# A change to a kernel

A Trainium2 kernel in raw Bass. Each change is traced through the code before it is run; then its result is given, and at the end why.

## The inputs

From the reference program:

~~~python
kernel_name = 'mk_gnn_resnorm_d4_gnn_r32_36c5e9'
~~~

The reference program's inputs, by name, type and shape:

~~~text
x: float32 [3125, 16]
src: int32 [103125]
dst: int32 [103125]
edge_attr_16: float32 [103125, 16]
edge_attr_6: float32 [103125, 6]
L0_gnn_W_msg: float32 [16, 256]
L0_gnn_b_msg: float32 [256]
L0_gnn_W_attn: float32 [16, 256]
L0_gnn_b_attn: float32 [256]
L1_gnn_kW1: float32 [6, 128]
L1_gnn_kb1: float32 [128]
L1_gnn_kW2: float32 [128, 128]
L1_gnn_kb2: float32 [128]
L1_gnn_kW3: float32 [128, 256]
L1_gnn_kb3: float32 [256]
L1_gnn_root_W: float32 [4, 16, 16]
L1_gnn_root_b: float32 [4, 16]
L2_gnn_eps1: float32 []
L2_gnn_w1a: float32 [16, 16]
L2_gnn_b1a: float32 [16]
L2_gnn_w1b: float32 [16, 16]
L2_gnn_b1b: float32 [16]
L2_gnn_eps2: float32 []
L2_gnn_w2a: float32 [16, 16]
L2_gnn_b2a: float32 [16]
L2_gnn_w2b: float32 [16, 16]
L2_gnn_b2b: float32 [16]
L3_gnn_W1: float32 [6, 64]
L3_gnn_b1: float32 [64]
L3_gnn_W2: float32 [64, 256]
L3_gnn_b2: float32 [256]
L3_gnn_bias: float32 [16]
L3_gnn_gamma: float32 [16]
L3_gnn_beta: float32 [16]
~~~

## The kernel

This version passes the check below. Parts that the changes do not touch are left out, as marked.

~~~python
import concourse.bass as bass
from concourse import mybir
from contextlib import ExitStack
N = 3125
E = 103125
F = 16
P = 128
HI = -(-N // P)
NF = HI * F
NPAD = HI * P
CH = 512
TPC = CH // P
C = 4 * (-(-E // (4 * CH)))
T = C * TPC
EP = C * CH
W = F * F
HALF = W // 2
KD = 128
EH = 64
D16, D6 = 16, 6
DEPTH = 4
LN_EPS = 1e-5
# ... lines 23 to 33 stand in the diff
            if c >= lag:
                stage(c - lag, (c - lag) % 4, (c - lag) // 4)
    with eng.Fori(0, (C - lead) // 4) as i:
        for j in range(4):
            for stage, lag in stages:
                at = lead + j - lag
                stage(i * 4 + at, at % 4, i + at // 4)
    for c in range(C, C + max(lag for _, lag in stages)):
        for stage, lag in stages:
            if c - lag < C:
                stage(c - lag, (c - lag) % 4, (c - lag) // 4)
def turn(b, r):
# ... lines 46 to 60 stand in the diff
        def sb(name, shape, dt=f32):
            return ctx.enter_context(nc.sbuf_tensor(name, shape, dt))
        def sem(name):
            return ctx.enter_context(nc.semaphore(name))
# ... lines 65 to 80 stand in the diff
        kw1_sb = sb("kw1_sb", [D6 + 1, KD])
        kw2_sb = sb("kw2_sb", [P, KD])
        kb2_sb = sb("kb2_sb", [P, 1])
        kw3_sb = sb("kw3_sb", [P, W])
        l3w1_sb = sb("l3w1_sb", [D6 + 1, EH])
# ... lines 86 to 88 left out
        xn = sb("xn", [P, CH])
        nodes = sb("nodes", [P, CH])
# ... lines 91 to 93 left out
        st = sb("st", [P, 6, HI])
        fs = sb("fs", [P, 4, F])
        inv_deg = sb("inv_deg", [P, HI])
        inv_deg1 = sb("inv_deg1", [P, HI])
# ... lines 98 to 113 stand in the diff
        e1 = [area(6), area(7)]
        dd = [area(8), area(9)]
        rel = [area(10), area(11)]
        aa, bb = [area(12), area(13)], [area(14), area(15)]
# ... lines 118 to 142 stand in the diff
        edges_loaded = sem("edges_loaded")
        consts_made = sem("consts_made")
        start_made = sem("start_made")
        start_stored = sem("start_stored")
        setup_chain = sem("setup_chain")
# ... lines 148 to 156 stand in the diff
        a_xe, a_x, a_xr = sem("a_xe_ready"), sem("a_x_ready"), sem("a_xr_ready")
        a_wa, a_wm = sem("a_wa_ready"), sem("a_wm_ready")
        a_e2, a_e1, a_m, a_u = sem("a_e2_ready"), sem("a_e1_ready"), sem("a_m_ready"), sem("a_u_ready")
        a_carry, a_d = sem("a_carry_ready"), sem("a_d_ready")
        a_rel, a_ab = sem("a_rel_ready"), sem("a_ab_ready")
        a_be, a_q = sem("a_be_ready"), sem("a_q_ready")
        a_t, a_rows = sem("a_transposed"), sem("a_rows_ready")
        a_end = sem("a_end_index_ready")
        a_sent = sems("a_sums_sent", 2)
        sums_loaded = sem("sums_loaded")
        m6_loaded = sems("m6_loaded", 2)
        n_h1ps, n_h1, n_h2ps, n_h2 = sem("n_h1ps"), sem("n_h1"), sem("n_h2ps"), sem("n_h2")
        n_stored = sems("n_h2_stored", 2)
        hb_loaded = sems("hb_loaded", 2)
# ... lines 171 to 177 stand in the diff
        act_in, act_out = sem("act_in"), sem("act_out")
        node_chain = sem("node_chain")
        nodes_ready = sem("nodes_ready")
        table_stored = sem("table_stored")
        out_stored = sem("out_stored")
        N_LOADS = 14
        block = ctx.enter_context(nc.Block())
# ... lines 185 to 191 stand in the diff
            sp.dma_start(kb2_sb[:, :], kb2).then_inc(loaded, 16)
            sp.dma_start(con[:, :], consts).then_inc(loaded, 16)
            sp.dma_start(kw3_sb[:, :], kw3).then_inc(loaded, 16)
            sp.dma_start(kb3_f, kb3.partition_broadcast(P)).then_inc(loaded, 16)
            sp.dma_start(wa_sb[:, :], w_attn).then_inc(loaded, 16)
            sp.dma_start(wm_sb[:, :], w_msg).then_inc(loaded, 16)
            sp.dma_start(l3w1_sb[:, :], l3w1).then_inc(loaded, 16)
# ... lines 199 to 201 left out
            sp.dma_start(eps_sb[:, :], eps).then_inc(loaded, 16)
            sp.wait_ge(consts_made, 1)
# ... lines 204 to 214 stand in the diff
                if started(c, 2):
                    sp.wait_ge(a_e1, c - 1)
                sp.dma_start(e16[q], ef16[:, bass.ds(c * CH, CH)]).then_inc(a_e16[q], 16)
# ... lines 218 to 224 left out
            for p in range(1, PHASES):
# ... lines 226 to 228 left out
                def load_m6(c, b, r, p=p):
# ... lines 230 to 232 left out
                    sp.dma_start(m6[q], ef6[:, bass.ds(c * CH, CH)]).then_inc(m6_loaded[q], 16)
                def store_h2(c, b, r):
                    sp.wait_ge(n_h2, c + 1)
                    sp.dma_start(h2_d[bass.ds(c, 1), :, :].rearrange("o p n -> (o p) n"), hb[b % 2]).then_inc(n_stored[b % 2], 16)
                def load_hidden(c, b, r, p=p):
# ... lines 238 to 251 stand in the diff
            sp.dma_start(out[(HI - 1) * P:N, :], nodes[0:N - (HI - 1) * P, (HI - 1) * F:NF]).then_inc(out_stored, 16)
# ... lines 253 to 273 stand in the diff
                            xg[:, b, k * F:(k + 1) * F], None, tables[p],
                            bass.IndirectOffsetOnAxis(ap=idx[:, b, k:k + 1], axis=0)).then_inc(xg_loaded[b], 16)
                def send_sums(c, b, r):
                    q = b % 2
                    if started(c, 2):
                        pool.wait_ge(a_sent[q], turn(b, r) * (16 * TPC))
                    pool.nop(nofuse=True)
                    g.tensor_copy(idx_end[:, q, :], end_row[:, bass.ds(c * TPC, TPC)]).then_inc(a_end, 1)
                    pool.wait_ge(a_end, c + 1)
                    pool.wait_ge(a_rows, c * TPC + TPC)
# ... lines 284 to 296 stand in the diff
            def expand(c, b, r):
                act.wait_ge(xg_loaded[b], (r + 1) * (16 * TPC))
# ... lines 299 to 320 left out
                s.activation(aa[q], rel[1], ACT.Exp, scale=-1.0).then_inc(a_ab, 1)
            def copy_rows(c, b, r):
# ... lines 323 to 331 stand in the diff
                nonlocal n_copy
                n_copy += 1
                act.wait_ge(zt_ready, n_copy)
                s.copy(zt_sb[:, :], ps_t).then_inc(zt_copied, 1)
            def fn(dst_ap, src_ap, func):
# ... lines 337 to 339 left out
                s.activation(dst_ap, src_ap, func).then_inc(act_out, 1)
            fn(st[:, 3, :], st[:, 2, :], ACT.Sqrt)
            def gelu1(c, b, r):
# ... lines 343 to 362 stand in the diff
            fn(st[:, 3, :], st[:, 2, :], ACT.Sqrt)
            act.wait_ge(nodes_ready, L3)
# ... lines 365 to 377 stand in the diff
                q = b % 2
# ... lines 379 to 381 left out
                for h in range(2):
                    for k in range(TPC):
                        last = te.transpose(ps_x[:, h * CH + k * P:h * CH + (k + 1) * P],
# ... lines 385 to 394 left out
                for h in range(2):
                    last = te.matmul(ps_wm[:, h * CH:(h + 1) * CH], wm_sb[:, h * HALF:(h + 1) * HALF], e16[q], start=True, stop=True)
                last.then_inc(a_wm, 1)
            def rows(c, b, r):
                pe.wait_ge(a_q, c + 1)
                for k in range(TPC):
                    if started(c, 1) or k >= 2:
                        pe.wait_ge(a_rows, c * TPC + k - 1)
                    for n, part in enumerate((ss[b % 2], qq[b % 2])):
                        for h in range(2):
                            last = te.transpose(ps_rows[k % 2][:, n * W + h * HALF:n * W + (h + 1) * HALF],
# ... lines 406 to 424 stand in the diff
                n_dense += 1
                pe.wait_ge(z_ready, n_dense)
                for q in range(4):
                    last = te.transpose(ps_t[:, q * P:(q + 1) * P], nodes[:, q * P:(q + 1) * P], ident)
                last.then_inc(zt_ready, 1)
                pe.wait_ge(zt_copied, n_dense)
                for q in range(4):
                    last = te.matmul(ps_o[:, q * P:(q + 1) * P], zt_sb[:, q * P:(q + 1) * P], nw[:, wi, :], start=True, stop=True)
# ... lines 433 to 444 stand in the diff
                        pe.wait_ge(n_h2, c)
                    te.matmul(ps_h2, kw2_sb[:, :], h1[b % 2], start=True, stop=True).then_inc(n_h2ps, 1)
                def weights(c, b, r, p=p):
# ... lines 448 to 451 left out
                    pe.wait_ge(w_free, c + (p - 1) * C + 1)
                    for k in range(TPC):
                        o = ps_w[b % 2][:, k * W:(k + 1) * W]
                        te.matmul(o, hb[b % 2][:, k * P:(k + 1) * P], kw3_sb[:, :], start=True, stop=False)
                        last = te.matmul(o, ones_rows[:, :], kb3_rows[:, :], start=False, stop=True)
# ... lines 457 to 465 stand in the diff
                    for k in range(TPC):
# ... lines 467 to 482 stand in the diff
                    dense(W_1A)
# ... lines 484 to 492 left out
        def _(dve):
# ... lines 494 to 496 left out
                def done(op, wait=True):
                    n[0] += 1
                    op.then_inc(chain, 1)
                    if wait:
                        dve.wait_ge(chain, base + n[0])
# ... lines 502 to 514 left out
            done(v.tensor_tensor(kb3_r, kb3_r, kb3_m, ALU.subtract))
            for row, part in ((0, kb3_h), (32, kb3_m), (64, kb3_r)):
# ... lines 517 to 534 stand in the diff
                dve.wait_ge(a_wa, c + 1)
# ... lines 536 to 538 left out
                v.tensor_tensor(e2, ps_wa, xr[q], ALU.mult).then_inc(a_e2, 1)
# ... lines 540 to 543 left out
                for h in range(2):
                    last = v.tensor_tensor_scan(mm[:, h, 1:CH + 1], neg[q], e2[:, h * CH:(h + 1) * CH],
# ... lines 546 to 557 left out
            def sums(c, b, r):
# ... lines 559 to 565 left out
                for dst_ap, src_ap in ((ss, bb[q]), (qq, be)):
                    for h in range(2):
                        at = slice(h * CH, (h + 1) * CH)
                        before = dst_ap[1 - q][:, (h + 1) * CH - 1:(h + 1) * CH] if started(c, 1) else 0.0
                        last = v.tensor_tensor_scan(dst_ap[q][:, at], aa[q][:, at], src_ap[:, at], before, ALU.mult, ALU.add)
# ... lines 571 to 576 left out
            def blocks(ap):
                return ap.rearrange("p (h f) -> p h f", f=F)
            def over_f(ap):
                return ap.unsqueeze(2).broadcast_to([P, HI, F])
# ... lines 581 to 587 stand in the diff
                dve.sem_inc(act_in, 1)
# ... lines 589 to 609 left out
            done(v.tensor_tensor(num, num, den, ALU.mult))
# ... lines 611 to 618 stand in the diff
                    for q in range(2):
# ... lines 620 to 657 stand in the diff
                    done(v.tensor_tensor(inv_deg[:, :], st[:, 1, :], inv_deg1[:, :], ALU.mult))
                if p < L2:
# ... lines 660 to 712 left out
def kernel(**inputs):
# ... lines 714 to 727 left out
    src = np.zeros(EP, np.int32)
    src[:E] = a['src']
    dst = np.full(EP, NPAD, np.int32)
    dst[:E] = a['dst']
    nxt = np.full(EP, -1, np.int32)
# ... lines 733 to 738 stand in the diff
        for q in range(P // F):
            node_w[q * F:(q + 1) * F, n, q * F:(q + 1) * F] = m
    rows = list(a['L1_gnn_root_b']) + [a[f'L2_gnn_{k}'] for k in ('b1a', 'b1b', 'b2a', 'b2b')] + \
        [a[f'L3_gnn_{k}'] for k in ('bias', 'gamma', 'beta')]
    node_b = np.ascontiguousarray(np.broadcast_to(np.stack(rows), (P, NBR, F)))
    eps = np.ascontiguousarray(np.broadcast_to(np.stack([a['L2_gnn_eps1'], a['L2_gnn_eps2']]), (P, 2)))
# ... lines 745 to 755 stand in the diff
        'kw1': with_bias(a['L1_gnn_kW1'], a['L1_gnn_kb1']),
        'kw2': a['L1_gnn_kW2'], 'kb2': a['L1_gnn_kb2'].reshape(KD, 1),
# ... lines 758 to 772 left out
~~~

## The check

Each version is built for the chip and then run in the instruction-level simulator with its race detector on. The run must end, and the outputs must be finite and agree with the reference within bounds. A version can fail by a data race, a semaphore race, a deadlock, NaN or inf, wrong values, a read of memory that it has not written, or a refusal by the build. The simulator fills memory that was never written with NaN and refuses most reads of bytes that still belong to an earlier tile.

## Change 1, to the kernel above

~~~diff
--- before.py
+++ after.py
@@ -23,11 +23,29 @@
 BN_EPS = 1e-5
 NEG = -3.0e38
 FAR = 1 << 20
+CB = C // 2
+LT = 2 * TPC
+SW = 2 * W + 1
+GROUP = 8
+NG = CH // (GROUP * F)
 PHASES = 1 + DEPTH + 2 + 1
 L0, L1, L2, L3 = 0, 1, 1 + DEPTH, 3 + DEPTH
 W_ROOT, W_1A, W_1B, W_2A, W_2B, NWM = 0, 4, 5, 6, 7, 8
 B_ROOT, B_1A, B_1B, B_2A, B_2B, B_BIAS, B_GAMMA, B_BETA, NBR = 0, 4, 5, 6, 7, 8, 9, 10, 11
-K_ID, K_IOTA, K_SEL, K_VALID, NK = 0, P, 2 * P, 2 * P + F, 2 * P + F + HI
+K_ID, K_IOTA, K_VALID, K_KEY, NK = 0, P, 2 * P, 2 * P + HI, 2 * P + HI + CH // (8 * F)
+def by_pe(p):
+    if p == L0:
+        return ()
+    return (1, 3) if p in (L2, L2 + 1) else (3,)
+def fetched(p, b):
+    return sum(C // 4 for q in range(p) if b not in by_pe(q))
+GB = [0] * PHASES
+KB = [[0, 0] for _ in range(PHASES)]
+for _p in range(1, PHASES):
+    GB[_p] = GB[_p - 1] + len(by_pe(_p - 1)) * (C // 4)
+    KB[_p] = [KB[_p - 1][_q] + (C // 4) * sum(_b // 2 == _q for _b in by_pe(_p - 1)) for _q in range(2)]
+def nth(bs, b, r):
+    return r * len(bs) + bs.index(b)
 def pipeline(eng, stages, lead=4):
     for c in range(lead):
         for stage, lag in stages:
@@ -46,15 +64,18 @@
     return r * 2 + b // 2
 def started(c, n):
     return not isinstance(c, int) or c >= n
-def gnn_resnorm(nc, x, src_t, dst_t, dst_next_t, dst_row, dst_prev_row, ef16, ef6, w_attn, w_msg,
+def gnn_resnorm(nc, x, src_t, dst_t, dst_next_t, dst_row, dst_prev_row, src_row, dst_last, dst_after, edge_no, ef16, ef6, w_attn, w_msg,
                 kw1, kw2, kb2, kw3, kb3, l3w1, l3w2, node_w, node_b, eps, consts, out):
-    f32, bf16, i32 = mybir.dt.float32, mybir.dt.bfloat16, mybir.dt.int32
+    f32, bf16, f16, i32 = mybir.dt.float32, mybir.dt.bfloat16, mybir.dt.float16, mybir.dt.int32
     ALU, ACT, X = mybir.AluOpType, mybir.ActivationFunctionType, mybir.AxisListType.X
     v, s, g, te = nc.vector, nc.scalar, nc.gpsimd, nc.tensor
     tables = [x] + [nc.dram_tensor(f"node_table_{p}", (NPAD, F), f32, kind="Internal").ap()
                     for p in range(1, PHASES)]
     start_d = nc.dram_tensor("start_mask", (EP,), f32, kind="Internal").ap()
-    sums_d = nc.dram_tensor("softmax_sums", (NPAD, 2 * W), f32, kind="Internal").ap()
+    sums_d = nc.dram_tensor("softmax_sums", (NPAD, SW), f32, kind="Internal").ap()
+    dst_d = nc.dram_tensor("dst_half", (EP,), f16, kind="Internal").ap()
+    key_d = nc.dram_tensor("src_key", (EP,), f16, kind="Internal").ap()
+    y_d = {w: nc.dram_tensor(f"tile_sums_{w}", (EP + 1, w), f32, kind="Internal").ap() for w in (F, F + 1)}
     h2_d = nc.dram_tensor("edge_hidden", (C, P, CH), f32, kind="Internal").ap()
     ctx = ExitStack()
     with ctx:
@@ -65,16 +86,16 @@
         def sems(name, n):
             return [sem(f"{name}_{k}") for k in range(n)]
         src_sb = sb("src_sb", [P, T], i32)
-        dlo = sb("dlo", [P, T])
-        dhi = sb("dhi", [P, T])
+        dcol = sb("dcol", [P, T])
         end_row = sb("end_row", [P, T], i32)
+        last_row = sb("last_row", [P, HI], i32)
         con = sb("con", [P, NK])
         ident, iota = con[:, K_ID:K_ID + P], con[:, K_IOTA:K_IOTA + P]
-        sel, valid = con[:, K_SEL:K_SEL + F], con[:, K_VALID:K_VALID + HI]
+        valid, key_of = con[:, K_VALID:K_VALID + HI], con[:, K_KEY:K_KEY + NG]
         nw = sb("nw", [P, NWM, P])
         nb = sb("nb", [P, NBR, F])
         eps_sb = sb("eps_sb", [P, 2])
-        zer = sb("zer", [P, CH])
+        zer = sb("zer", [P, SW])
         ones = sb("ones", [P, P])
         wa_sb = sb("wa_sb", [D16 + 1, W])
         wm_sb = sb("wm_sb", [D16 + 1, W])
@@ -98,16 +119,19 @@
         idx = sb("idx", [P, 4, TPC], i32)
         idx_end = sb("idx_end", [P, 2, TPC], i32)
         xg = sb("xg", [P, 4, TPC * F])
-        msg = sb("msg", [P, TPC, F])
+        msg = sb("msg", [P, 2, TPC, F + 1])
+        last_sb = sb("last_sb", [CB, 2, LT], i32)
         arena = sb("arena", [P, 30 * 2 * CH])
         def area(k, n=2 * CH):
             return arena[:, k * 2 * CH:k * 2 * CH + n]
         def halves(k, rows=P):
             return [arena[0:rows, k * 2 * CH + q * CH:k * 2 * CH + (q + 1) * CH] for q in range(2)]
-        dst_i, nxt_i, row_i, prv_i, tmp_i = (area(k, T).bitcast(i32) for k in range(5))
-        start, end_f = area(5, T), area(6, T)
-        kb3_f, kb3_r = area(7, W), area(8, W)
-        kb3_h, kb3_m = (area(k, W // 2).bitcast(bf16) for k in (9, 10))
+        dst_i, nxt_i, row_i, prv_i, tmp_i, src_i = (area(k, T).bitcast(i32) for k in range(6))
+        start, end_f = area(6, T), area(7, T)
+        drow_h = area(8, T // 2).bitcast(f16)
+        kb3_f, kb3_r = area(9, W), area(10, W)
+        kb3_h, kb3_m = (area(k, W // 2).bitcast(bf16) for k in (11, 12))
+        key_h = area(13, T // 2).bitcast(f16)
         e16, neg = halves(0, D16 + 1), halves(1)
         xr = [area(2), area(3)]
         e2, u = area(4), area(5)
@@ -118,25 +142,39 @@
         be = area(16)
         ss, qq = [area(17), area(18)], [area(19), area(20)]
         xe = [area(21), area(22)]
-        rows_sq = [[halves(23 + 2 * q + k // 2)[k % 2] for k in range(TPC)] for q in range(2)]
-        mm = arena[:, 27 * 2 * CH:27 * 2 * CH + 2 * (CH + 1)].rearrange("p (h n) -> p h n", h=2)
-        sq = arena[:, 0:HI * 2 * W].rearrange("p (h c) -> p h c", h=HI)
-        ohi = arena[:, 15 * 1024:15 * 1024 + T * HI // 2].bitcast(bf16).rearrange("p (t h) -> p t h", h=HI)
+        rows_sq = arena[:, 23 * 1024:23 * 1024 + 2 * TPC * SW].rearrange("p (q k c) -> p q k c", q=2, k=TPC)
+        mm = arena[:, 28 * 1024 - 512:28 * 1024 - 512 + 2 * (CH + 1)].rearrange("p (h n) -> p h n", h=2)
+        e_no = area(29, T)
+        sq = arena[:, 0:HI * SW].rearrange("p (h c) -> p h c", h=HI)
         hb = halves(0)
         prod = area(1)
         m6 = halves(2, D6 + 1)
         h1 = halves(3)
         h3 = halves(4, EH + 1)
-        oh = [halves(5)[q].rearrange("p (k n) -> p k n", k=TPC) for q in range(2)]
-        mv = [arena[:, (6 + 2 * q) * 1024:(6 + 2 * q) * 1024 + TPC * (NF + HI)].rearrange("p (k n) -> p k n", k=TPC)
-              for q in range(2)]
+        same = [h.rearrange("p (k n) -> p k n", k=TPC) for h in halves(5)]
+        drow = [area(k, CH).bitcast(f16) for k in (6, 7)]
+        keys = [arena[:, (8 + q) * 1024:(8 + q) * 1024 + CH // 2].bitcast(f16) for q in range(2)]
+        hot = area(10).bitcast(bf16).rearrange("p (g n) -> p g n", g=NG)
+        picked = area(11, CH)
+        ysum = [h[:, 0:TPC * (F + 1)] for h in halves(12)]
+        xs = [arena[:, 13 * 1024 + k * CH // 2:13 * 1024 + (k + 1) * CH // 2].bitcast(bf16) for k in range(3)]
+        xs_r = area(14, CH)
+        yg, agg = (h[:, 0:HI * (F + 1)] for h in halves(15))
+        lrow = arena[0:CB, 16 * 1024:16 * 1024 + LT * (F + 1)]
+        lmv = arena[0:CB, 17 * 1024:17 * 1024 + LT * HI * (F + 1)]
+        sel8 = arena[:, 21 * 1024:21 * 1024 + T * GROUP // 2].bitcast(bf16).rearrange("p (t h) -> p t h", h=GROUP)
+        l_lo = arena[0:CB, 25 * 1024:25 * 1024 + LT * P].rearrange("p (t n) -> p t n", t=LT)
+        l_hi = arena[0:CB, 26 * 1024:26 * 1024 + LT * HI].rearrange("p (t h) -> p t h", t=LT)
+        l_f = arena[0:CB, 26 * 1024 + 512:26 * 1024 + 512 + 4 * LT].rearrange("p (n t) -> p n t", n=4)
+        l_i = arena[0:CB, 26 * 1024 + 600:26 * 1024 + 600 + LT].bitcast(i32)
+        s_i, s_f = area(27, T).bitcast(i32), area(28, T)
         psum = ctx.enter_context(nc.psum_tensor("psum", [P, 8 * CH], f32))
         def bank(k, n=CH):
             return psum[:, k * CH:k * CH + n]
         ps_x, ps_wa, ps_wm = bank(0, 2 * CH), bank(2, 2 * CH), bank(4, 2 * CH)
         ps_rows = [bank(6), bank(7)]
         ps_w = [bank(0, 2 * CH), bank(2, 2 * CH)]
-        ps_h1, ps_h2 = [bank(4), bank(5)], bank(6)
+        ps_h1, ps_h2, ps_g, ps_y = bank(4), bank(5), bank(6), bank(7, TPC * (F + 1))
         ps_t, ps_o = bank(4), bank(5)
         ps_agg = bank(7)
         loaded = sem("loaded")
@@ -148,9 +186,15 @@
         setup_done = sem("setup_done")
         idx_ready = sem("idx_ready")
         xg_loaded = sems("xg_loaded", 4)
-        mv_ready = sem("mv_ready")
-        mv_free = sem("mv_free")
-        agg_ready = sem("agg_ready")
+        drow_loaded, key_loaded = sems("drow_loaded", 2), sems("key_loaded", 2)
+        xs_ready = sem("xs_ready")
+        hot_ready, picks_ready, picked_ready, pick_done = sem("hot_ready"), sem("picks_ready"), sem("picked_ready"), sem("pick_done")
+        msg_ready = sem("msg_ready")
+        y_ready, y_copied = sem("y_ready"), sem("y_copied")
+        y_stored = sems("y_stored", 2)
+        zero_rows_stored = sem("zero_rows_stored")
+        last_loaded, lmv_ready = sem("last_loaded"), sem("lmv_ready")
+        yg_loaded, agg_ready = sem("yg_loaded"), sem("agg_ready")
         sums_zeroed = sem("sums_zeroed")
         a_e16 = sems("a_e16_loaded", 2)
         a_neg = sems("a_neg_loaded", 2)
@@ -171,7 +215,6 @@
         h3ps_ready, h3_ready = sem("h3ps_ready"), sem("h3_ready")
         w_ready = sem("w_ready")
         w_free = sem("w_free")
-        m_sum = sem("message_ready")
         bias_rows = sem("bias_rows")
         z_ready, zt_ready, zt_copied, dense_ready = sem("z_ready"), sem("zt_ready"), sem("zt_copied"), sem("dense_ready")
         col_in, col_out = sem("col_in"), sem("col_out")
@@ -185,7 +228,8 @@
         @block.sync
         def _(sp):
             for dst_ap, src_ap in ((dst_i, dst_t), (nxt_i, dst_next_t), (row_i, dst_row),
-                                   (prv_i, dst_prev_row), (src_sb[:, :], src_t)):
+                                   (prv_i, dst_prev_row), (src_sb[:, :], src_t), (src_i, src_row),
+                                   (last_sb[:, 0, :], dst_last), (last_sb[:, 1, :], dst_after), (e_no, edge_no)):
                 sp.dma_start(dst_ap, src_ap).then_inc(edges_loaded, 16)
             sp.dma_start(kw1_sb[:, :], kw1).then_inc(loaded, 16)
             sp.dma_start(kw2_sb[:, :], kw2).then_inc(loaded, 16)
@@ -204,11 +248,14 @@
             sp.dma_start(xn[:, 0:(HI - 1) * F].rearrange("p (h f) -> p h f", f=F),
                          x[0:(HI - 1) * P, :].rearrange("(h p) f -> p h f", p=P)).then_inc(loaded, 16)
             sp.dma_start(xn[0:N - (HI - 1) * P, (HI - 1) * F:NF], x[(HI - 1) * P:N, :]).then_inc(loaded, 16)
-            sp.wait_ge(start_made, 1)
-            sp.dma_start(start_d.rearrange("(p t) -> p t", p=P), start).then_inc(start_stored, 16)
+            sp.wait_ge(start_made, 3)
+            for dst_ap, src_ap in ((start_d, start), (dst_d, drow_h), (key_d, key_h)):
+                sp.dma_start(dst_ap.rearrange("(p t) -> p t", p=P), src_ap).then_inc(start_stored, 16)
             sp.wait_ge(setup_chain, 2)
             sp.dma_start(sums_d.rearrange("(h p) c -> p h c", p=P),
-                         zer[:, :].unsqueeze(1).broadcast_to([P, HI, CH])).then_inc(sums_zeroed, 16)
+                         zer[:, :].unsqueeze(1).broadcast_to([P, HI, SW])).then_inc(sums_zeroed, 16)
+            for w in (F, F + 1):
+                sp.dma_start(y_d[w][EP:EP + 1, :], zer[0:1, 0:w]).then_inc(zero_rows_stored, 16)
             sp.wait_ge(setup_done, 1)
             def load_l0(c, b, r):
                 q = b % 2
@@ -238,14 +285,42 @@
                     sp.wait_ge(w_free, c + (p - 1) * C + 1)
                     sp.dma_start(hb[b % 2], h2_d[bass.ds(c, 1), :, :].rearrange("o p n -> (o p) n"))\
                       .then_inc(hb_loaded[b % 2], 16)
+                def load_rows(c, b, r, p=p):
+                    idx_c, q = c + (p - 1) * C, b // 2
+                    if b % 2 == 0:
+                        if started(c, 4):
+                            sp.wait_ge(msg_ready, idx_c - 2)
+                            sp.nop(nofuse=True)
+                        sp.dma_start(drow[q], dst_d[bass.ds(c * CH, 2 * CH)].partition_broadcast(P)).then_inc(drow_loaded[q], 16)
+                    if b in by_pe(p):
+                        if started(c, 4):
+                            sp.wait_ge(hot_ready, nth(by_pe(p), b, r) + GB[p] + 1 - len(by_pe(p)))
+                            sp.nop(nofuse=True)
+                        sp.dma_start(keys[q], key_d[bass.ds(c * CH, CH)].partition_broadcast(P)).then_inc(key_loaded[q], 16)
+                def store_y(c, b, r, p=p):
+                    sp.wait_ge(y_copied, c + (p - 1) * C + 1)
+                    w = F + 1 if p == 1 else F
+                    sp.dma_start(y_d[w][bass.ds(c * CH, CH), :].rearrange("(p k) f -> p (k f)", k=TPC),
+                                 ysum[b % 2][:, 0:TPC * w]).then_inc(y_stored[b % 2], 16)
                 if p == 1:
-                    pipeline(sp, [(load_m6, 0), (store_h2, 3)])
+                    stages = [(load_m6, 0), (load_rows, 0), (store_h2, 3), (store_y, 3)]
+                elif p < L2:
+                    stages = [(load_hidden, 0), (load_rows, 0), (store_y, 3)]
+                elif p < L3:
+                    stages = [(load_rows, 0), (store_y, 3)]
+                else:
+                    stages = [(load_m6, 0), (load_rows, 0), (store_y, 3)]
+                pipeline(sp, stages)
+                if p == 1:
                     for q in range(2):
                         sp.wait_ge(n_stored[q], 16 * (C // 2))
-                elif p < L2:
-                    pipeline(sp, [(load_hidden, 0)])
-                elif p == L3:
-                    pipeline(sp, [(load_m6, 0)])
+                for q in range(2):
+                    sp.wait_ge(y_stored[q], 16 * (C // 2) * p)
+                w = F + 1 if p == 1 else F
+                lasts = y_d[w][0:EP, :].rearrange("(n p r) f -> p n r f", n=2, r=CH)[:, :, CH - TPC:CH, :]
+                for n in range(2):
+                    sp.dma_start(lrow[:, n * TPC * w:(n + 1) * TPC * w],
+                                 lasts[:, n, :, :].rearrange("p r f -> p (r f)")).then_inc(last_loaded, 16)
             sp.wait_ge(nodes_ready, PHASES)
             sp.dma_start(out[0:(HI - 1) * P, :].rearrange("(h p) f -> p h f", p=P),
                          nodes[:, 0:(HI - 1) * F].rearrange("p (h f) -> p h f", f=F)).then_inc(out_stored, 16)
@@ -253,21 +328,24 @@
             sp.wait_ge(out_stored, 32)
         @block.gpsimd
         def _(pool):
-            pool.wait_ge(edges_loaded, 16 * 5)
+            pool.wait_ge(edges_loaded, 16 * 9)
             pool.wait_ge(setup_done, 1)
             for p in range(PHASES):
                 if p:
                     pool.wait_ge(table_stored, 16 * p)
-                def gather(c, b, r, p=p):
+                mine = tuple(b for b in range(4) if b not in by_pe(p))
+                def gather(c, b, r, p=p, mine=mine):
+                    if b not in mine:
+                        return
                     if p == L0 and started(c, 4):
                         pool.wait_ge(a_xe, c - 3)
                     elif p in (L2, L2 + 1) and started(c, 4):
-                        pool.wait_ge(mv_ready, c + (p - 1) * C - 3)
+                        pool.wait_ge(y_ready, c + (p - 1) * C - 3)
                     elif started(c, 4):
                         pool.wait_ge(w_free, c + (p - 1 if p < L2 else DEPTH) * C - 1)
                     pool.nop(nofuse=True)
                     g.tensor_copy(idx[:, b, :], src_sb[:, bass.ds(c * TPC, TPC)]).then_inc(idx_ready, 1)
-                    pool.wait_ge(idx_ready, c + p * C + 1)
+                    pool.wait_ge(idx_ready, nth(mine, b, r) + sum(fetched(p, k) for k in range(4)) + 1)
                     pool.nop(nofuse=True)
                     for k in range(TPC):
                         pool.indirect_dma_start(
@@ -284,13 +362,22 @@
                     pool.nop(nofuse=True)
                     for k in range(TPC):
                         pool.indirect_dma_start(
-                            sums_d, bass.IndirectOffsetOnAxis(ap=idx_end[:, q, k:k + 1], axis=0), rows_sq[q][k], None,
+                            sums_d, bass.IndirectOffsetOnAxis(ap=idx_end[:, q, k:k + 1], axis=0), rows_sq[:, q, k, :], None,
                             bounds_check=NPAD - 1, oob_is_err=False).then_inc(a_sent[q], 16)
                 if p == L0:
                     pool.wait_ge(sums_zeroed, 16)
                     pipeline(pool, [(gather, 0), (send_sums, 5)], lead=8)
                 else:
                     pipeline(pool, [(gather, 0)])
+                    for q in range(2):
+                        pool.wait_ge(y_stored[q], 16 * (C // 2) * p)
+                    pool.wait_ge(zero_rows_stored, 32)
+                    pool.wait_ge(nodes_ready, 1)
+                    w = F + 1 if p == 1 else F
+                    for h in range(HI):
+                        pool.indirect_dma_start(
+                            yg[:, h * w:(h + 1) * w], None, y_d[w],
+                            bass.IndirectOffsetOnAxis(ap=last_row[:, h:h + 1], axis=0)).then_inc(yg_loaded, 16)
         @block.scalar
         def _(act):
             act.wait_ge(loaded, 16 * (N_LOADS + 1))
@@ -323,9 +410,10 @@
                 q = b % 2
                 if started(c, 2):
                     act.wait_ge(a_sent[q], turn(b, r) * (16 * TPC))
+                s.copy(rows_sq[:, q, :, 2 * W:SW], e_no[:, bass.ds(c * TPC, TPC)].unsqueeze(2))
                 for k in range(TPC):
                     act.wait_ge(a_t, c * TPC + k + 1)
-                    s.copy(rows_sq[q][k], ps_rows[k % 2]).then_inc(a_rows, 1)
+                    s.copy(rows_sq[:, q, k, 0:2 * W], ps_rows[k % 2]).then_inc(a_rows, 1)
             pipeline(act, [(expand, 0), (copy_x, 1), (exps, 2), (copy_rows, 3)], lead=8)
             n_copy = n_fn = 0
             def copy_zt():
@@ -343,20 +431,31 @@
                 act.wait_ge(n_h1ps, c + 1)
                 if started(c, 2):
                     act.wait_ge(n_h2ps, c - 1)
-                s.activation(h1[b % 2], ps_h1[b % 2], ACT.Gelu_apprx_tanh).then_inc(n_h1, 1)
+                s.activation(h1[b % 2], ps_h1, ACT.Gelu_apprx_tanh).then_inc(n_h1, 1)
             def gelu2(c, b, r):
                 act.wait_ge(n_h2ps, c + 1)
                 if started(c, 2):
                     act.wait_ge(n_stored[b % 2], turn(b, r) * 16)
                     act.wait_ge(w_free, c + 1)
                 s.activation(hb[b % 2], ps_h2, ACT.Gelu_apprx_tanh, bias=kb2_sb[:, 0:1]).then_inc(n_h2, 1)
-            act.wait_ge(nodes_ready, 1)
-            pipeline(act, [(gelu1, 0), (gelu2, 1)])
+            def copy_y(p):
+                def copy(c, b, r):
+                    q, w = b % 2, F + 1 if p == 1 else F
+                    act.wait_ge(y_ready, c + (p - 1) * C + 1)
+                    if started(c, 2):
+                        act.wait_ge(y_stored[q], (turn(b, r) + (p - 1) * (C // 2)) * 16)
+                    s.copy(ysum[q][:, 0:TPC * w], ps_y[:, 0:TPC * w]).then_inc(y_copied, 1)
+                return copy
             for i in range(DEPTH):
+                act.wait_ge(nodes_ready, i + 1)
+                pipeline(act, [(gelu1, 0), (gelu2, 1), (copy_y(1), 3)] if i == 0 else [(copy_y(i + 1), 0)])
                 copy_zt()
                 fn(nodes[:, 0:NF], t1[:, 0:NF], ACT.Gelu_apprx_tanh)
             fn(st[:, 3, :], st[:, 2, :], ACT.Sqrt)
-            for i in range(4):
+            for p in (L2, L2 + 1):
+                act.wait_ge(nodes_ready, p)
+                pipeline(act, [(copy_y(p), 0)])
+                copy_zt()
                 copy_zt()
             fn(t2[:, 0:NF], t1[:, 0:NF], ACT.Exp)
             fn(st[:, 3, :], st[:, 2, :], ACT.Ln)
@@ -365,13 +464,12 @@
             def relu3(c, b, r):
                 act.wait_ge(h3ps_ready, c + 1)
                 act.wait_ge(w_free, c + DEPTH * C + 1)
-                s.activation(h3[b % 2][0:EH, :], ps_h1[b % 2][0:EH, :], ACT.Relu).then_inc(h3_ready, 1)
-            pipeline(act, [(relu3, 0)])
+                s.activation(h3[b % 2][0:EH, :], ps_h1[0:EH, :], ACT.Relu).then_inc(h3_ready, 1)
+            pipeline(act, [(relu3, 0), (copy_y(L3), 2)])
             fn(fs[:, 3, :], fs[:, 2, :], ACT.Sqrt)
             fn(st[:, 3, :], st[:, 2, :], ACT.Sqrt)
         @block.tensor
         def _(pe):
-            pe.sem_inc(mv_free, 2)
             pe.wait_ge(loaded, 16 * (N_LOADS + 1))
             pe.wait_ge(consts_made, 2)
             def project(c, b, r):
@@ -406,19 +504,6 @@
                                                 part[:, h * CH + k * P:h * CH + (k + 1) * P], ident)
                     last.then_inc(a_t, 1)
             pipeline(pe, [(project, 0), (rows, 2)])
-            def zero_agg():
-                te.matmul(ps_agg[:, 0:NF + HI], ones[:, :], zer[:, 0:NF + HI], start=True, stop=False, skip_group_check=True)
-            def scatter_of(p, cols):
-                def scatter(c, b, r):
-                    pe.wait_ge(mv_ready, c + (p - 1) * C + 1)
-                    for k in range(TPC):
-                        last = te.matmul(ps_agg[:, 0:cols], oh[b % 2][:, k, :], mv[b % 2][:, k, 0:cols],
-                                         start=False, stop=False, skip_group_check=True)
-                    last.then_inc(mv_free, 1)
-                return scatter
-            def end_agg(p):
-                te.matmul(ps_agg[:, 0:NF + HI], ones[:, :], zer[:, 0:NF + HI], start=False, stop=True,
-                          skip_group_check=True).then_inc(agg_ready, 1)
             n_dense = 0
             def dense(wi):
                 nonlocal n_dense
@@ -433,12 +518,38 @@
                 last.then_inc(dense_ready, 1)
             for p in range(1, PHASES):
                 pe.wait_ge(nodes_ready, p)
-                zero_agg()
+                def gather_of(p):
+                    def gather(c, b, r):
+                        if b not in by_pe(p):
+                            return
+                        n = nth(by_pe(p), b, r) + GB[p]
+                        pe.wait_ge(hot_ready, n + 1)
+                        if started(c, 4) or nth(by_pe(p), b, 0) > 0:
+                            pe.wait_ge(picked_ready, n)
+                        for k in range(TPC):
+                            for j in range(NG):
+                                for part in range(3):
+                                    last = te.matmul(ps_g[:, k * P:(k + 1) * P], hot[:, j, k * P:(k + 1) * P],
+                                                     xs[part][:, j * P:(j + 1) * P],
+                                                     start=(j == 0 and part == 0), stop=(j == NG - 1 and part == 2))
+                        last.then_inc(picks_ready, 1)
+                    return gather
+                def tile_sums(c, b, r, p=p):
+                    w = F + 1 if p == 1 else F
+                    pe.wait_ge(msg_ready, c + (p - 1) * C + 1)
+                    if p in (L2, L2 + 1) and b not in by_pe(p):
+                        pe.wait_ge(xg_loaded[b], (r + 1) * (16 * TPC) + fetched(p, b) * 16 * TPC)
+                    if started(c, 1):
+                        pe.wait_ge(y_copied, c + (p - 1) * C)
+                    for k in range(TPC):
+                        sent = xg[:, b, k * F:(k + 1) * F] if p in (L2, L2 + 1) else msg[:, b % 2, k, 0:w]
+                        last = te.matmul(ps_y[:, k * w:(k + 1) * w], same[b % 2][:, k, :], sent, start=True, stop=True)
+                    last.then_inc(y_ready, 1)
                 def first(c, b, r):
                     pe.wait_ge(m6_loaded[b % 2], turn(b, r) * 16 + 16)
-                    if started(c, 2):
-                        pe.wait_ge(n_h1, c - 1)
-                    te.matmul(ps_h1[b % 2], kw1_sb[:, :], m6[b % 2], start=True, stop=True).then_inc(n_h1ps, 1)
+                    if started(c, 1):
+                        pe.wait_ge(n_h1, c)
+                    te.matmul(ps_h1, kw1_sb[:, :], m6[b % 2], start=True, stop=True).then_inc(n_h1ps, 1)
                 def second(c, b, r):
                     pe.wait_ge(n_h1, c + 1)
                     if started(c, 1):
@@ -457,9 +568,9 @@
                     last.then_inc(w_ready, 1)
                 def hidden3(c, b, r):
                     pe.wait_ge(m6_loaded[b % 2], (turn(b, r) + C // 2 + 1) * 16)
-                    if started(c, 2):
-                        pe.wait_ge(h3_ready, c - 1)
-                    te.matmul(ps_h1[b % 2][0:EH, :], l3w1_sb[:, :], m6[b % 2], start=True, stop=True).then_inc(h3ps_ready, 1)
+                    if started(c, 1):
+                        pe.wait_ge(h3_ready, c)
+                    te.matmul(ps_h1[0:EH, :], l3w1_sb[:, :], m6[b % 2], start=True, stop=True).then_inc(h3ps_ready, 1)
                 def weights3(c, b, r):
                     pe.wait_ge(h3_ready, c + 1)
                     pe.wait_ge(w_free, c + DEPTH * C + 1)
@@ -467,16 +578,22 @@
                         last = te.matmul(ps_w[b % 2][:, k * W:(k + 1) * W], h3[b % 2][:, k * P:(k + 1) * P], l3w2_sb[:, :],
                                          start=True, stop=True)
                     last.then_inc(w_ready, 1)
+                pe.wait_ge(xs_ready, p)
                 if p == 1:
-                    pipeline(pe, [(first, 0), (second, 1), (weights, 2), (scatter_of(p, NF + HI), 3)])
+                    pipeline(pe, [(gather_of(p), 0), (first, 0), (second, 1), (weights, 2), (tile_sums, 3)])
                 elif p < L2:
-                    pipeline(pe, [(weights, 0), (scatter_of(p, NF), 1)])
+                    pipeline(pe, [(gather_of(p), 0), (weights, 1), (tile_sums, 2)])
                 elif p < L3:
-                    pipeline(pe, [(scatter_of(p, NF), 0)])
+                    pipeline(pe, [(gather_of(p), 0), (tile_sums, 2)])
                 else:
                     pe.wait_ge(bias_rows, 1)
-                    pipeline(pe, [(hidden3, 0), (weights3, 1), (scatter_of(p, NF), 2)])
-                end_agg(p)
+                    pipeline(pe, [(gather_of(p), 0), (hidden3, 0), (weights3, 1), (tile_sums, 2)])
+                w = F + 1 if p == 1 else F
+                pe.wait_ge(lmv_ready, p)
+                for t in range(LT):
+                    last = te.matmul(ps_agg[:, 0:HI * w], l_lo[:, t, :], lmv[:, t * HI * w:(t + 1) * HI * w],
+                                     start=(t == 0), stop=(t == LT - 1))
+                last.then_inc(agg_ready, 1)
                 if p < L2:
                     dense(W_ROOT + p - 1)
                 elif p == L2:
@@ -517,18 +634,20 @@
                 done(v.tensor_copy(kb3_rows[row:row + 1, :], part[row:row + 1, :]))
                 done(v.memset(ones_rows[row:row + 1, :], 1.0))
             dve.sem_inc(consts_made, 1)
-            dve.wait_ge(edges_loaded, 16 * 5)
+            dve.wait_ge(edges_loaded, 16 * 9)
             done(v.tensor_tensor(start, row_i, prv_i, ALU.not_equal))
             v.tensor_scalar(start, start, NEG, None, ALU.mult).then_inc(start_made, 1)
+            v.tensor_scalar(drow_h, row_i, -2048.0, None, ALU.add).then_inc(start_made, 1)
+            done(v.tensor_scalar(tmp_i, src_i, 10, 7, ALU.arith_shift_right, ALU.logical_shift_left))
+            done(v.tensor_scalar(src_i, src_i, P - 1, None, ALU.bitwise_and))
+            v.tensor_tensor(key_h, tmp_i, src_i, ALU.add).then_inc(start_made, 1)
             done(v.tensor_tensor(end_f, dst_i, nxt_i, ALU.not_equal))
             done(v.tensor_scalar(end_f, end_f, -float(FAR), float(FAR), ALU.mult, ALU.add))
             done(v.tensor_tensor(end_row[:, :], end_f, dst_i, ALU.add))
-            done(v.tensor_scalar(tmp_i, dst_i, 7, None, ALU.arith_shift_right))
-            done(v.tensor_copy(dhi[:, :], tmp_i))
-            done(v.tensor_scalar(tmp_i, dst_i, P - 1, None, ALU.bitwise_and))
-            done(v.tensor_copy(dlo[:, :], tmp_i))
+            done(v.tensor_scalar(dcol[:, :], dst_i, -2048.0, None, ALU.add))
+            done(v.memset(msg[:, :, :, :], 1.0))
             done(v.memset(mm[:, :, 0:1], 0.0))
-            dve.wait_ge(start_stored, 16)
+            dve.wait_ge(start_stored, 48)
             dve.sem_inc(setup_done, 1)
             def front(c, b, r):
                 q = b % 2
@@ -581,7 +700,7 @@
             def over_h(ap):
                 return ap.unsqueeze(1).broadcast_to([P, HI, F])
             N1, N2, ND = blocks(t1[:, 0:NF]), blocks(t2[:, 0:NF]), blocks(nodes[:, 0:NF])
-            XN, AGG, DENSE = blocks(xn[:, 0:NF]), blocks(ps_agg[:, 0:NF]), blocks(ps_o[:, 0:NF])
+            XN, DENSE = blocks(xn[:, 0:NF]), blocks(ps_o[:, 0:NF])
             def function():
                 nonlocal n_fn
                 n_fn += 1
@@ -611,8 +730,24 @@
             done(v.tensor_reduce(N2, num.rearrange("p h (i o) -> p h o i", i=F), X, ALU.add))
             done(v.tensor_tensor(N1, N2, XN, ALU.add))
             layernorm()
-            done(v.tensor_tensor(ohi, iota[:, 0:HI].unsqueeze(1).broadcast_to([P, T, HI]),
-                                 dhi[:, :].unsqueeze(2).broadcast_to([P, T, HI]), ALU.is_equal))
+            e_of = sq[:, :, 2 * W:SW].rearrange("p h o -> p (h o)")
+            done(v.tensor_scalar(st[:, 0, :], e_of, 0.0, float(EP + 1), ALU.is_equal, ALU.mult))
+            done(v.tensor_scalar(st[:, 1, :], e_of, -1.0, None, ALU.add))
+            done(v.tensor_tensor(last_row[:, :], st[:, 0, :], st[:, 1, :], ALU.add))
+            done(v.tensor_scalar(s_i, src_sb[:, :], 7, GROUP - 1, ALU.logical_shift_right, ALU.bitwise_and))
+            done(v.tensor_copy(s_f, s_i))
+            done(v.tensor_tensor(sel8, iota[:, 0:GROUP].unsqueeze(1).broadcast_to([P, T, GROUP]),
+                                 s_f.unsqueeze(2).broadcast_to([P, T, GROUP]), ALU.is_equal))
+            iota_l = iota[0:CB, :].unsqueeze(1).broadcast_to([CB, LT, P])
+            done(v.tensor_tensor(l_f[:, 0, :], last_sb[:, 0, :], last_sb[:, 1, :], ALU.is_equal))
+            done(v.tensor_scalar(l_i, last_sb[:, 0, :], P - 1, None, ALU.bitwise_and))
+            done(v.tensor_copy(l_f[:, 1, :], l_i))
+            done(v.tensor_scalar(l_i, last_sb[:, 0, :], 7, None, ALU.logical_shift_right))
+            done(v.tensor_scalar(l_f[:, 2, :], l_i, 1.0, None, ALU.add))
+            done(v.tensor_tensor(l_f[:, 3, :], l_f[:, 2, :], l_f[:, 0, :], ALU.mult))
+            done(v.tensor_scalar(l_f[:, 2, :], l_f[:, 3, :], -1.0, None, ALU.add))
+            done(v.tensor_tensor(l_lo, iota_l, l_f[:, 1, :].unsqueeze(2).broadcast_to([CB, LT, P]), ALU.is_equal))
+            done(v.tensor_tensor(l_hi, iota_l[:, :, 0:HI], l_f[:, 2, :].unsqueeze(2).broadcast_to([CB, LT, HI]), ALU.is_equal))
             dve.sem_inc(nodes_ready, 1)
             for p in range(1, PHASES):
                 if p == L3:
@@ -620,38 +755,78 @@
                         done(v.memset(h3[q][EH:EH + 1, :], 1.0))
                     dve.sem_inc(bias_rows, 1)
                 wp = p - 1 if p < L2 else DEPTH
+                done(v.tensor_copy(xs[0], nodes[:, :]))
+                done(v.tensor_tensor(xs_r, nodes[:, :], xs[0], ALU.subtract))
+                done(v.tensor_copy(xs[1], xs_r))
+                done(v.tensor_tensor(xs[2], xs_r, xs[1], ALU.subtract))
+                dve.sem_inc(xs_ready, 1)
+                def hots(c, b, r, p=p):
+                    if b not in by_pe(p):
+                        return
+                    q, n = b // 2, nth(by_pe(p), b, r) + GB[p]
+                    dve.wait_ge(key_loaded[q], (r + KB[p][q] + 1) * 16)
+                    if started(c, 4) or nth(by_pe(p), b, 0) > 0:
+                        dve.wait_ge(picks_ready, n)
+                    for j in range(NG):
+                        last = v.tensor_scalar(hot[:, j, :], keys[q], key_of[:, j:j + 1], None, ALU.is_equal)
+                    last.then_inc(hot_ready, 1)
                 def message(c, b, r, p=p, wp=wp):
-                    q = b % 2
-                    dve.wait_ge(xg_loaded[b], (r + p * (C // 4) + 1) * (16 * TPC))
+                    q, at = b % 2, c + (p - 1) * C
+                    plain = p in (L2, L2 + 1)
                     x_rows = xg[:, b, :].rearrange("p (k f) -> p k f", f=F)
-                    if p not in (L2, L2 + 1):
-                        dve.wait_ge(w_ready, c + wp * C + 1)
-                        v.tensor_tensor(prod.rearrange("p (k i o) -> p k i o", i=F, o=F),
-                                        ps_w[q].rearrange("p (k i o) -> p k i o", i=F, o=F),
-                                        x_rows.unsqueeze(3).broadcast_to([P, TPC, F, F]), ALU.mult).then_inc(w_free, 1)
-                    dve.wait_ge(mv_free, c + (p - 1) * C + 1)
-                    v.tensor_tensor(oh[q], iota.unsqueeze(1).broadcast_to([P, TPC, P]),
-                                    dlo[:, bass.ds(c * TPC, TPC)].unsqueeze(2).broadcast_to([P, TPC, P]), ALU.is_equal)
-                    hot = ohi[:, bass.ds(c * TPC, TPC), :]
-                    if p == 1:
-                        v.tensor_copy(mv[q][:, :, NF:NF + HI], hot)
-                    if p in (L2, L2 + 1):
-                        sent = x_rows
-                    else:
-                        dve.wait_ge(w_free, c + wp * C + 3)
-                        if started(c, 1):
-                            dve.wait_ge(mv_ready, c + (p - 1) * C)
-                        v.tensor_reduce(msg[:, :, :], prod.rearrange("p (k i o) -> p k o i", i=F, o=F), X, ALU.add)\
-                         .then_inc(m_sum, 1)
-                        dve.wait_ge(m_sum, c + wp * C + 1)
-                        sent = msg[:, :, :]
-                    v.tensor_tensor(mv[q][:, :, 0:NF].rearrange("p k (h f) -> p k h f", f=F),
-                                    sent.unsqueeze(2).broadcast_to([P, TPC, HI, F]),
-                                    hot.unsqueeze(3).broadcast_to([P, TPC, HI, F]), ALU.mult).then_inc(mv_ready, 1)
-                pipeline(dve, [(message, 0)])
+                    if b in by_pe(p):
+                        n = nth(by_pe(p), b, r) + GB[p]
+                        dve.wait_ge(picks_ready, n + 1)
+                        if started(c, 4) or nth(by_pe(p), b, 0) > 0:
+                            dve.wait_ge(pick_done, n)
+                        if plain and started(c, 4):
+                            dve.wait_ge(y_ready, at - 3)
+                        pk = picked.rearrange("p (k h f) -> p k h f", k=TPC, f=F)
+                        v.tensor_tensor(pk, ps_g.rearrange("p (k h f) -> p k h f", k=TPC, f=F),
+                                        sel8[:, bass.ds(c * TPC, TPC), :].unsqueeze(3).broadcast_to([P, TPC, GROUP, F]),
+                                        ALU.mult).then_inc(picked_ready, 1)
+                    elif not plain:
+                        dve.wait_ge(xg_loaded[b], (r + 1) * (16 * TPC) + fetched(p, b) * 16 * TPC)
+                    if started(c, 2):
+                        dve.wait_ge(y_ready, at - 1)
+                    dve.wait_ge(drow_loaded[b // 2], (r + (p - 1) * (C // 4) + 1) * 16)
+                    def compare():
+                        for k in range(TPC):
+                            o = q * CH + k * P
+                            last = v.tensor_scalar(same[q][:, k, :], drow[b // 2][:, o:o + P],
+                                                   dcol[:, bass.ds(c * TPC + k, 1)], None, ALU.is_equal)
+                        return last
+                    if b in by_pe(p):
+                        dve.wait_ge(picked_ready, n + 1)
+                        v.tensor_reduce(x_rows, pk.rearrange("p k h f -> p k f h"), X, ALU.add).then_inc(pick_done, 1)
+                        if plain:
+                            dve.wait_ge(pick_done, n + 1)
+                    if plain:
+                        compare().then_inc(msg_ready, 1)
+                        return
+                    if b in by_pe(p):
+                        dve.wait_ge(pick_done, n + 1)
+                    dve.wait_ge(w_ready, c + wp * C + 1)
+                    v.tensor_tensor(prod.rearrange("p (k i o) -> p k i o", i=F, o=F),
+                                    ps_w[q].rearrange("p (k i o) -> p k i o", i=F, o=F),
+                                    x_rows.unsqueeze(3).broadcast_to([P, TPC, F, F]), ALU.mult).then_inc(w_free, 1)
+                    compare()
+                    dve.wait_ge(w_free, c + wp * C + 3)
+                    v.tensor_reduce(msg[:, q, :, 0:F], prod.rearrange("p (k i o) -> p k o i", i=F, o=F), X, ALU.add)\
+                     .then_inc(msg_ready, 1)
+                    dve.wait_ge(msg_ready, at + 1)
+                pipeline(dve, [(hots, 0), (message, 2 if p == 1 else 1)])
+                w = F + 1 if p == 1 else F
+                dve.wait_ge(last_loaded, 32 * p)
+                v.tensor_tensor(lmv[:, 0:LT * HI * w].rearrange("p (t h f) -> p t h f", t=LT, f=w),
+                                lrow[:, 0:LT * w].rearrange("p (t f) -> p t f", f=w).unsqueeze(2).broadcast_to([CB, LT, HI, w]),
+                                l_hi.unsqueeze(3).broadcast_to([CB, LT, HI, w]), ALU.mult).then_inc(lmv_ready, 1)
                 dve.wait_ge(agg_ready, p)
+                dve.wait_ge(yg_loaded, 16 * HI * p)
+                done(v.tensor_tensor(agg[:, 0:HI * w], yg[:, 0:HI * w], ps_agg[:, 0:HI * w], ALU.add))
+                AGG = agg[:, 0:HI * w].rearrange("p (h f) -> p h f", f=w)[:, :, 0:F]
                 if p == 1:
-                    deg = ps_agg[:, NF:NF + HI]
+                    deg = agg[:, 0:HI * w].rearrange("p (h f) -> p h f", f=w)[:, :, F:w].rearrange("p h o -> p (h o)")
                     done(v.tensor_scalar(st[:, 0, :], deg, 1.0, None, ALU.max))
                     done(v.reciprocal(inv_deg1[:, :], st[:, 0, :]))
                     done(v.tensor_scalar(st[:, 1, :], deg, 0.0, None, ALU.is_gt))
@@ -733,6 +908,9 @@
     nxt[:-1] = dst[1:]
     prv = np.full(EP, -1, np.int32)
     prv[1:] = dst[:-1]
+    rows_of = np.arange(1, EP + 1, dtype=np.float32).reshape(C, P, TPC)
+    edge_no = np.ascontiguousarray(rows_of.transpose(1, 0, 2).reshape(P, T))
+    by_chunk = np.stack([dst[P - 1::P], nxt[P - 1::P]]).reshape(2, 2, CB, TPC).transpose(0, 2, 1, 3).reshape(2, CB, LT)
     mats = list(a['L1_gnn_root_W']) + [a[f'L2_gnn_{k}'] for k in ('w1a', 'w1b', 'w2a', 'w2b')]
     node_w = np.zeros((P, NWM, P), np.float32)
     for n, m in enumerate(mats):
@@ -745,11 +923,12 @@
     consts = np.zeros((P, NK), np.float32)
     consts[:, K_ID:K_ID + P] = np.eye(P)
     consts[:, K_IOTA:K_IOTA + P] = np.arange(P)
-    consts[np.arange(P), K_SEL + np.arange(P) % F] = 1.0
+    consts[:, K_KEY:K_KEY + NG] = np.arange(P)[:, None] + P * np.arange(NG)[None, :]
     consts[:, K_VALID:K_VALID + HI] = (np.arange(HI)[None, :] * P + np.arange(P)[:, None]) < N
     data = {
         'x': a['x'], 'src_t': tiles(src), 'dst_t': tiles(dst), 'dst_next_t': tiles(nxt),
-        'dst_row': dst.reshape(P, T), 'dst_prev_row': prv.reshape(P, T),
+        'dst_row': dst.reshape(P, T), 'dst_prev_row': prv.reshape(P, T), 'src_row': src.reshape(P, T),
+        'dst_last': by_chunk[0], 'dst_after': by_chunk[1], 'edge_no': edge_no,
         'ef16': padded(a['edge_attr_16']), 'ef6': padded(a['edge_attr_6']),
         'w_attn': with_bias(a['L0_gnn_W_attn'], a['L0_gnn_b_attn']),
         'w_msg': with_bias(a['L0_gnn_W_msg'], a['L0_gnn_b_msg']),
~~~

### Trace

1. Hunks in order.
   - Constants: CB, LT, SW, GROUP, NG, and the tables `by_pe`, `fetched`, `GB`, `KB`.
   - DRAM: `sums_d` widens to 513 columns; `dst_d`, `key_d` and `y_d` are new.
   - SBUF: `dlo`/`dhi` become `dcol`; `last_row`, `last_sb`, a doubled `msg` and a wider `zer` appear; the arena is re-laid.
   - PSUM: h1, h2, g, y take banks 4 to 7, with `ps_agg` also on bank 7.
   - Semaphores: `mv_*` and `m_sum` go; hot/picks/picked/pick, `msg_ready`, `y_*`, `last_loaded`, `lmv_ready`, `yg_loaded` and others arrive.
   - SP gains `load_rows`, `store_y` and the `lasts` load. Pool skips `by_pe` chunks and gathers `yg`. ACT gains `copy_y` and the edge-number column. PE gains `gather_of`, `tile_sums` and the boundary matmul. DVE gains `hots` and a new `message`.
   - Host arrays match.

2. Sizes: HI=25, C=204, T=816, EP=104448, CB=102, LT=8, SW=513, NG=4, L2=5, L3=7, PHASES=8. An area is 1024 floats.
   - L0 time: `sq` is 12825 floats. `rows_sq` spans 23552 to 27656, `mm` 28160 to 29186, and `e_no` starts at 29696.
   - Later phases: `hot` is 2048 bf16 = area 10; `picked` 512; `xs` 13312 to 14080; `yg`/`agg` 425 of 512 each; `lrow` 136; `lmv` 17408 to 20808; `sel8` 21504 to 24768; `l_lo` fills area 25; `l_f` and `l_i` do not meet.
   - `key_h` in area 13 stays clear of the kb3 areas 9 to 12. No overlap among live buffers.

3. Setup. `start_made` is raised three times by DVE, each after its inputs pass `done`; SP waits 3. Three DMAs give 48, and DVE waits 48 before `setup_done`. The loads into e16 and neg, over `dst_i` and `nxt_i`, follow `setup_done`. dst−2048 lies in −2048..1152 and keys in 0..511, both exact in f16.

4. Is `e_no` ready when ACT copies it? ACT itself does not wait `edges_loaded`. It has passed `expand`, which waits `xg_loaded`; Pool issued that after `edges_loaded` 16*9, all nine loads. The column copy has no increment, but later ACT copies on the strict FIFO raise `a_rows`, on which Pool waits.

5. Aggregation arithmetic. `same` compares `drow[o+e']` with `dcol` of tile c*4+k, so row e' of `ps_y` is the tile's sum for that edge's node. `store_y` puts it at row c*512+4p+k; `edge_no` is that row plus one. Only a node's last edge scatters it. An empty node gives 104449−1 = 104448, the zero row. A tile whose last edge continues is added through `l_lo`/`l_hi`; `lasts` takes rows 508..511 of each chunk, which is p=127, with t = n*4+k matching `by_chunk`. A tile that ends its node is flagged −1 and is counted only through `yg`. Padding has hi=25 and matches nothing. `msg` column 16 is memset to 1 and gives the degree in phase 1.

6. PE gather arithmetic. Node n sits at partition n&127, column group n>>10, sub-block (n>>7)&7. Key p+128j selects it, `sel8` picks the block, and three bf16 parts restore the value. Columns 400..511 of `nodes` enter `xs`; their first write is in left-out lines, though `dense` transposes the same columns.

7. Counts. `fetched(p,b)` gives 51 per earlier gathered phase, so chunk 0 of phase 2 waits 64+102*64 on `xg_loaded[0]`. `GB[5]`=204, `KB[5]`=[0,204]. In phase 5, c=3 has n=205, so `hots` waits `picks_ready` 205, raised by chunk 1's gather at n=204. Key reload for b=1, r=1 has n=206 and waits `hot_ready` 205, meaning the previous user of keys[0] (n=204) is finished.

8. Are buffers overwritten early? `drow` for chunks c, c+1 waits `msg_ready` c−2 relative to the phase, so c−3 and c−4 are compared. `same` and `msg` wait `y_ready` at−1, so chunk c−2 has been consumed. `xg[1]`/`xg[3]` written by DVE in plain phases wait `y_ready` at−3. `picked` waits `pick_done` n; `ps_g` waits `picked_ready` n; `ps_y` waits `y_copied`; `ysum` waits `y_stored`.

9. Does a completion semaphore mix two DMAs in flight? The Trainium skill's DMA page warns that a later DMA's early increments can fill an earlier count. `store_y(c)` follows `copy_y(c)`, which waited for store c−2 on the same `y_stored`. `drow_loaded` and `key_loaded` loads follow consumption of the prior load. `last_loaded` and `yg_loaded` waits cover the whole batch.

10. Banks. The Trainium skill's PSUM page makes same-bank, same-quadrant access by two engines at the same time an error. `ps_h1` is now single: `first(c)` waits `n_h1` c and `hidden3(c)` waits `h3_ready` c. `ps_y` and `ps_agg` share bank 7, yet the boundary matmul waits `lmv_ready`, which follows `last_loaded`, all `y_stored` and so all copies. The next phase's bank-7 write follows `nodes_ready`. Each DVE op has at most one PSUM input, and no open accumulation groups interleave.

11. Deadlock, phase 1, step c. PE runs gather(c), first(c), second(c−1), weights(c−2), tile_sums(c−3); DVE runs hots(c), message(c−2). gather needs hots(c), which precedes the message on DVE and needs SP's step-c key. SP then needs store_y(c−4), served by PE step c−1. weights(c−2) needs chunk c−4's product, from DVE step c−2. tile_sums(c−3) needs message(c−3), from DVE step c−1, and copy_y(c−4), from ACT step c−1. gelu2(c−1) needs store_h2(c−3) in SP step c, after load_rows(c), which needs only message(c−3). No cycle.

12. Other phases. In phases 2 to 4, SP step c needs message(c−2) and tile_sums(c−3), both from step c−1. In phases 5 and 6, message(c−1) needs tile_sums(c−3), PE step c−1; gather(c) needs message(c−2), DVE step c−1. In phase 7, relu3(c−1) needs chunk c−3's product, DVE step c−2. ACT now issues two `copy_zt` per L2 phase, four in all as before.

13. Phase ends. Pool waits `y_stored`, the zero rows and `nodes_ready` 1 before reading `last_row`. DVE waits `agg_ready` and `yg_loaded`, so the next phase cannot rewrite `y_d`, `yg` or `xs` early. SP's gate before the phase-1 loads over `sq` lies in left-out lines.

14. Legality. f16 streams with f32 `[P,1]` scalars are allowed by the Vector page. `dcol[:, bass.ds(c * TPC + k, 1)]` is a pointer scalar at a register offset; the Trainium skill does not say whether the builder takes it. Merging `"p h o -> p (h o)"` with o=1 is a smaller builder question.

15. No ordering, count or indexing fault was found. The riskiest new access is the shared bank 7, closed by `pe.wait_ge(lmv_ready, p)`. Residual risk is a build refusal of the dynamic scalar or an unseen line. The forecast is a pass.

Verdict before the run: it passes the check (chance of passing: 77 in 100).

### Result

The version passed the check.

## Why change 1 passed

A near version failed with a data race:

~~~text
RaceCondition: Single-core race (core 0)
WRITE(arena) without proper synchronization with prior op READ(arena) which is Activation instruction #16, but this WRITE is only synchronized with Activation instructions through #11.
Prior Instruction I-3146 : ACT TensorCopy out=[dt.float32@arena_set+24064:[[30720, 128], [513, 4]]] in=[dt.float32@arena_set+29696:[[30720, 128], [1, 4]]] 
[cut]
~~~

From that version to this one:

~~~diff
--- before.py
+++ after.py
@@ -144,5 +144,5 @@
         xe = [area(21), area(22)]
         rows_sq = arena[:, 23 * 1024:23 * 1024 + 2 * TPC * SW].rearrange("p (q k c) -> p q k c", q=2, k=TPC)
-        mm = arena[:, 28 * 1024:28 * 1024 + 2 * (CH + 1)].rearrange("p (h n) -> p h n", h=2)
+        mm = arena[:, 28 * 1024 - 512:28 * 1024 - 512 + 2 * (CH + 1)].rearrange("p (h n) -> p h n", h=2)
         e_no = area(29, T)
         sq = arena[:, 0:HI * SW].rearrange("p (h c) -> p h c", h=HI)
~~~

The easiest place to break was the arena layout around `mm` and `e_no`. Here `mm` starts at 28 * 1024 - 512 = 28160 and spans 2 * 513 = 1026 floats, so it ends before 29186. `rows_sq` ends before 27656, and `e_no = area(29, T)` starts at 29696. Nothing overlaps.

In the near version `mm` started at 28672 and ended before 29698. It therefore covered 29696 and 29697, the first two columns of `e_no`. The named read is the ACT copy `in=[dt.float32@arena_set+29696`, four columns into `arena_set+24064`: chunk 0's edge-number copy in `copy_rows`. The message as printed, which is cut, does not name the writer. It is likely the DVE `tensor_tensor_scan` into `mm[:, h, 1:CH + 1]`, whose h = 1 row ends at 29697.

No wait orders that write after the ACT read, because the code treats the two as separate buffers. The rule comes from the message: a write needs synchronization with another engine's prior read of the same bytes. The line that keeps this version right is the `mm = arena[:, 28 * 1024 - 512:...` slice. On a chip (not run) the scan could also replace edge numbers of the first two tiles, whatever the order of that pair.

The trace in hindsight. The forecast was right. Step 2 decided it: its `mm` range 28160 to 29186 and `e_no` at 29696 recount correctly, though step 15 ranks bank 7 as riskiest.

Two steps are false. Step 11 says `load_rows(c)` "needs only message(c−3)". For b = 3 it does not wait `msg_ready` at all; it waits `hot_ready` for chunk c−4's key comparison. That comparison stands in DVE step c−4, so no cycle follows. Step 3 says that each raise of `start_made` comes after its inputs pass `done`; the input of `drow_h` is `row_i`, a DMA load that `dve.wait_ge(edges_loaded, 16 * 9)` covers instead, so the order holds.

The result settles step 14's doubt about the register-offset scalar and the merge with o = 1, and shows no fault at the places that steps 6 and 13 left to unseen lines (first write of the `nodes` columns, SP's gate before phase 1). Step 4's FIFO order holds in the simulator; on a chip not run.

To carry over. When a change repacks hand-placed views of one arena, compute each view's start and exclusive end, including extra columns such as the 2 * (CH + 1) of a scan buffer, and compare it with every neighbour live in the same phase.
